# A change to a kernel

A Trainium2 kernel in Tile for eight cores. Each change is traced through the code before it is run; then its result is given, and at the end why.

## The inputs

From the reference program:

~~~python
kernel_name = 'mk_macaron_d1_jaxref_r8_aeec90'
_drawn_inputs = setup_float32
def setup_float32(seed: int=0):
    np.random.seed(seed)
    _w = jnp.asarray
    def _L0_attn_setup():
        import jax, jax.numpy as jnp
        import numpy as np
        B, L, D, P = (4, 512, 128, 32)
        EPS = 1e-08
        def _feature_map(x):
            return jax.nn.elu(x) + 1.0
        key = jax.random.key(0)
        kx, kq, kk, kv, kp = jax.random.split(key, 5)
        x = jax.random.normal(kx, (B, L, D), dtype=jnp.float32)
        scale = 1.0 / np.sqrt(D)
        Wq = jax.random.uniform(kq, (D, D), jnp.float32, -scale, scale)
        Wk = jax.random.uniform(kk, (D, D), jnp.float32, -scale, scale)
        Wv = jax.random.uniform(kv, (D, D), jnp.float32, -scale, scale)
        g = jax.random.normal(kp, (D, P), dtype=jnp.float32)
        proj, _ = jnp.linalg.qr(g, mode='reduced')
        return {'x': x, 'Wq': Wq, 'Wk': Wk, 'Wv': Wv, 'proj': proj}
    _L0_attn_in = _L0_attn_setup()
    def _L0_ffn_setup():
        import jax, jax.numpy as jnp
        import numpy as np
        D_MODEL = 128
        D_FF = 512
        N_EXPERTS = 4
        key = jax.random.key(0)
        ks = jax.random.split(key, 8)
        s_in = 1.0 / np.sqrt(D_MODEL)
        s_ff = 1.0 / np.sqrt(D_FF)
        x = jax.random.normal(ks[0], (4, 256, D_MODEL), dtype=jnp.float32)
        W1 = jax.random.uniform(ks[1], (N_EXPERTS, D_MODEL, D_FF), jnp.float32, -s_in, s_in)
        b1 = jax.random.uniform(ks[2], (N_EXPERTS, D_FF), jnp.float32, -s_in, s_in)
        W2 = jax.random.uniform(ks[3], (N_EXPERTS, D_FF, D_MODEL), jnp.float32, -s_ff, s_ff)
        b2 = jax.random.uniform(ks[4], (N_EXPERTS, D_MODEL), jnp.float32, -s_ff, s_ff)
        Wg = jax.random.uniform(ks[5], (D_MODEL, N_EXPERTS), jnp.float32, -s_in, s_in)
        bg = jax.random.uniform(ks[6], (N_EXPERTS,), jnp.float32, -s_in, s_in)
        return {'x': x, 'W1': W1, 'b1': b1, 'W2': W2, 'b2': b2, 'Wg': Wg, 'bg': bg}
    _L0_ffn_in = _L0_ffn_setup()
    _d = {'L0_attn_x': _L0_attn_in['x'], 'L0_attn_Wq': _L0_attn_in['Wq'], 'L0_attn_Wk': _L0_attn_in['Wk'], 'L0_attn_Wv': _L0_attn_in['Wv'], 'L0_attn_proj': _L0_attn_in['proj'], 'L0_ffn_W1': _L0_ffn_in['W1'], 'L0_ffn_b1': _L0_ffn_in['b1'], 'L0_ffn_W2': _L0_ffn_in['W2'], 'L0_ffn_b2': _L0_ffn_in['b2'], 'L0_ffn_Wg': _L0_ffn_in['Wg'], 'L0_ffn_bg': _L0_ffn_in['bg']}
    _x0 = _d['L0_attn_x']
    _d['L0_attn_x'] = jax.random.normal(jax.random.fold_in(jax.random.key(0), 1), (2, 2048, 128), dtype=_x0.dtype)
    del _x0
    return _d
def setup_float32(seed=0):
    import zlib
    import numpy as np
    out = dict(_drawn_inputs(seed))
    spreads = {}
    factors = {}
    for name, (base, spread) in spreads.items():
        noise = np.random.default_rng([zlib.crc32(name.encode()), seed]).standard_normal(out[name].shape)
        drawn = base * np.exp(spread * noise) if base else spread * noise
        out[name] = jnp.asarray(drawn.astype(out[name].dtype))
    for name, factor in factors.items():
        out[name] = (out[name] * factor).astype(out[name].dtype)
    return out
def setup_inputs():
    return {k: jnp.asarray(v).astype(jnp.bfloat16) for k, v in setup_float32(0).items()}
~~~

## The kernel

This version passes the check below.

~~~python
import numpy as np
import ml_dtypes
from concourse import bass, mybir
BF = mybir.dt.bfloat16
F32 = mybir.dt.float32
ALU = mybir.AluOpType
ACT = mybir.ActivationFunctionType
AX = mybir.AxisListType
PS = bass.MemoryType.PSUM
def input_shard_spec():
    return {"L0_attn_x": (None, ("core_a", "core_b", "hbm"), None)}
def _tables():
    ident = np.eye(128, dtype=np.float32)
    cen = np.eye(128, dtype=np.float32)
    cen[127, :] = -1.0
    cen[:, 127] = 0.0
    return np.concatenate([ident, cen], axis=1).astype(ml_dtypes.bfloat16)
def kernel(tc, ins, outs):
    nc = tc.nc
    out = outs[0]
    V, S, G, T = nc.vector, nc.scalar, nc.gpsimd, nc.tensor
    groups = [list(range(8))]
    with (
        tc.tile_pool(name="const", bufs=1) as cp,
        tc.tile_pool(name="work", bufs=2) as wp,
        tc.tile_pool(name="ps_y", bufs=1, space=PS) as py,
    ):
        ybank = [py.tile([128, 512], F32, name=f"ybank{i}") for i in range(2)]
        mbank = [py.tile([128, 512], F32, name=f"mbank{i}") for i in range(2)]
        hb = [py.tile([128, 1024], F32, name=f"hb{i}") for i in range(2)]
        ctr = {"y": 0, "m": 0, "h": 0}
        def hslot(n):
            ctr["h"] += 1
            return hb[ctr["h"] % 2][:, 0:n]
        cring = []
        def cslot():
            cring.append(cring.pop(0))
            return cring[-1][:, 0:512]
        def pmt(dt=F32):
            h = mbank[ctr["m"] % 2]
            ctr["m"] += 1
            return h[:] if dt == F32 else h[:].bitcast(BF)
        def yt():
            ctr["y"] += 1
            return ybank[ctr["y"] % 2][:, 0:256].rearrange("p (c d) -> p c d", c=2)
        tab_d = nc.inline_tensor(_tables(), name="tables")
        xin = cp.tile([128, 2, 2, 128], BF, name="xin")
        nc.sync.dma_start(out=xin[:, 0], in_=ins["L0_attn_x"][0].rearrange("(p c) d -> p c d", c=2))
        tab = cp.tile([128, 256], BF, name="tab")
        nc.sync.dma_start(out=tab[:], in_=tab_d[:, :])
        ident, cen = tab[:, 0:128], tab[:, 128:256]
        w1 = [cp.tile([128, 2, 512], BF, name=f"w1_{i}") for i in range(2)]
        w1p = cp.tile([128, 4, 512], BF, name="w1p")
        nc.sync.dma_start(out=w1[0][:], in_=ins["L0_ffn_W1"][0:2].rearrange("e d f -> d e f"))
        nc.sync.dma_start(out=xin[:, 1], in_=ins["L0_attn_x"][1].rearrange("(c p) d -> p c d", c=2))
        nc.sync.dma_start(out=w1[1][:], in_=ins["L0_ffn_W1"][2:4].rearrange("e d f -> d e f"))
        wsrc = cp.tile([128, 512], BF, name="wsrc")
        V.memset(wsrc[:], 0.0)
        actw = cp.tile([128, 8], F32, name="actw")
        S.activation(actw[:], wsrc[:, 0:8], ACT.Gelu)
        wgh = cp.tile([128, 2, 4], BF, name="wgh")
        V.memset(wgh[:], 0.0)
        xnT = [cp.tile([128, 256], BF, name=f"xnT{i}") for i in range(2)]
        for i in range(2):
            V.memset(xnT[i][:], 1.0)
        row0 = cp.tile([128, 128], BF, name="row0")
        V.memset(row0[:], 0.0)
        V.memset(row0[0:1], 1.0)
        b2r = cp.tile([128, 4, 128], BF, name="b2r")
        V.memset(b2r[:], 0.0)
        G.dma_start(out=w1p[127:128], in_=ins["L0_ffn_b1"][:, :].unsqueeze(0))
        wg = cp.tile([128, 4], BF, name="wg")
        nc.sync.dma_start(out=wg[:], in_=ins["L0_ffn_Wg"][:, :])
        nc.sync.dma_start(out=wgh[127:128, 0, :], in_=ins["L0_ffn_bg"][:].unsqueeze(0))
        b2b = cp.tile([128, 4, 128], BF, name="b2b")
        nc.sync.dma_start(out=b2b[:], in_=ins["L0_ffn_b2"][:, :].unsqueeze(0).broadcast_to([128, 4, 128]))
        w2 = [cp.tile([128, 2, 4, 128], BF, name=f"w2_{i}") for i in range(2)]
        nc.sync.dma_start(out=w2[0][:], in_=ins["L0_ffn_W2"][0:2].rearrange("e (p c) d -> p e c d", c=4))
        nc.sync.dma_start(out=b2r[0:1], in_=ins["L0_ffn_b2"][:, :].unsqueeze(0))
        nc.sync.dma_start(out=w2[1][:], in_=ins["L0_ffn_W2"][2:4].rearrange("e (p c) d -> p e c d", c=4))
        proj = cp.tile([128, 32], BF, name="proj")
        nc.sync.dma_start(out=proj[:], in_=ins["L0_attn_proj"][:, :])
        wqkv = cp.tile([128, 3, 128], BF, name="wqkv")
        for i, nm in enumerate(("Wk", "Wq", "Wv")):
            nc.sync.dma_start(out=wqkv[:, i], in_=ins["L0_attn_" + nm][:, :])
        mhalf = cp.tile([128, 2], F32, name="mhalf")
        G.memset(mhalf[:], -0.5)
        mone = cp.tile([128, 2], F32, name="mone")
        G.memset(mone[:], -1.0)
        rst = cp.tile([128, 2, 4], F32, name="rst")
        G.memset(rst[:], 1.0)
        G.memset(rst[:, :, 0:1], 0.0)
        kfp = [cp.tile([128, 2, 128], BF, name=f"kfp{i}") for i in range(2)]
        for i in range(2):
            V.memset(kfp[i][:], 0.0)
        def warm(n, cols=512, bank=None):
            p = hslot(512) if bank is None else bank[:]
            for _ in range(n):
                T.matmul(p[:, 0:cols], lhsT=wsrc[:, 0:128], rhs=wsrc[:, 0:cols], start=True, stop=True)
        def stats1(x):
            st = wp.tile([128, 2, 6], F32, name="st")
            for c in range(2):
                V.bn_stats(st[:, c], x[:, c])
            return st
        def aggr(st):
            mv = wp.tile([128, 2, 2], F32, name="mv")
            for c in range(2):
                V.bn_aggr(mv[:, c], st[:, c])
            return mv
        def rsq(mv, eng=V):
            ve = wp.tile([128, 2], F32, name="ve")
            eng.tensor_scalar(ve[:], mv[:, :, 1], 1e-5, None, ALU.add)
            rs = wp.tile([128, 2], F32, name="rs")
            G.tensor_tensor(rs[:], ve[:], mhalf[:], ALU.pow)
            return rs
        def stats2(st):
            mv = aggr(st)
            return mv, rsq(mv)
        def stats(x):
            return stats2(stats1(x))
        def apply(x, mv, rs):
            xn = wp.tile([128, 2, 128], BF, name="xn")
            for c in range(2):
                V.tensor_scalar(xn[:, c], x[:, c], mv[:, c, 0:1], rs[:, c : c + 1], ALU.subtract, ALU.mult)
            return xn
        def transposed(xn):
            pt = pmt(BF)
            for c in range(2):
                T.transpose(pt[:, c * 128 : (c + 1) * 128], xn[c][:] if isinstance(xn, list) else xn[:, c], ident)
            return pt[:, 0:256]
        def evac_xnT(b, pt):
            V.tensor_copy(xnT[b][0:127], pt[0:127])
        gs = {}
        def W1(b, e, defer=False):
            hp = hslot(1024)
            for fc in range(4):
                T.matmul(hp[:, fc * 256 : (fc + 1) * 256], lhsT=w1p[:, e, fc::4], rhs=xnT[b][:], start=(fc % 2 == 0), stop=True, skip_group_check=True)
            g = wp.tile([128, 4, 256], BF, name=f"g{e}")
            def act():
                S.activation(g[:].rearrange("p a b -> p (a b)"), hp, ACT.Gelu)
            gs[b, e] = g
            if defer:
                return act
            act()
        def gate_mm(b):
            lg = pmt()
            for i in range(2):
                for k in range(2):
                    T.matmul(lg[:, i * 4 : i * 4 + 4], lhsT=xnT[b][:, i * 128 : (i + 1) * 128], rhs=wgh[:, k], start=(k == 0), stop=(k == 1))
            return lg[:, 0:8].rearrange("p (c e) -> p c e", c=2)
        def gate_a(lv):
            mx = wp.tile([128, 2], F32, name="mx")
            V.tensor_reduce(mx[:], lv, AX.X, ALU.max)
            m1 = wp.tile([128, 2, 4], F32, name="m1")
            for i in range(2):
                V.tensor_scalar(m1[:, i], lv[:, i], mx[:, i : i + 1], 0.5, ALU.is_ge, ALU.mult)
            return m1
        def gate_b(m1):
            cum = wp.tile([128, 2, 4], F32, name="cum")
            f = lambda t: t.rearrange("p c e -> p (c e)")
            V.tensor_tensor_scan(f(cum[:]), f(rst[:]), f(m1[:]), 0.0, ALU.mult, ALU.add)
            return cum
        def gate_c(m1, cum):
            m = wp.tile([128, 2, 4], F32, name="m")
            V.scalar_tensor_tensor(m[:], cum[:], 0.5, m1[:], ALU.is_equal, ALU.mult)
            return m
        def gate_m(lv):
            m1 = gate_a(lv)
            return gate_c(m1, gate_b(m1))
        def ybias(yp, e, act):
            src = b2b[:, e].unsqueeze(1).broadcast_to([128, 2, 128])
            S.copy(yp, src) if act else V.tensor_copy(yp, src)
            return yp
        def ytile(bank):
            return bank[:, 0:256].rearrange("p (c d) -> p c d", c=2)
        def W2(b, e, bank=None, half=False, pre=None):
            if pre is not None:
                yp = pre
            else:
                yp = yt() if bank is None else ytile(bank)
            W2h(yp, b, e, 0, pre is None)
            if half:
                return yp, lambda: W2h(yp, b, e, 1)
            W2h(yp, b, e, 1)
            return yp
        def W2h(yp, b, e, c, bias=True):
            g = gs[b, e]
            if c == 0 and bias:
                T.matmul(yp, lhsT=row0[:], rhs=b2r[:, e].unsqueeze(1).broadcast_to([128, 2, 128]), start=True, stop=False, skip_group_check=True)
            for fc in range(4):
                T.matmul(
                    yp[:, c],
                    lhsT=g[:, fc, c * 128 : (c + 1) * 128],
                    rhs=w2[e // 2][:, e % 2, fc],
                    start=False,
                    stop=(c == 1 and fc == 3),
                    skip_group_check=True,
                )
        def comb1(yp, e, m, acc, y, c):
            V.scalar_tensor_tensor(y[:, c], yp[:, c], m[:, c, e : e + 1], acc[:, c], ALU.mult, ALU.add)
        def comb(yp, e, m, acc, y):
            for c in range(2):
                comb1(yp, e, m, acc, y, c)
        def subm(x, mv, act):
            xc = wp.tile([128, 2, 128], BF, name="xc")
            for c in range(2):
                if act:
                    S.activation(xc[:, c], x[:, c], ACT.Identity, bias=mv[:, c, 0:1], scale=-1.0)
                else:
                    V.tensor_scalar(xc[:, c], x[:, c], mv[:, c, 0:1], -1.0, ALU.subtract, ALU.mult)
            return xc
        def qkv(pt, act, v0=None):
            xT = wp.tile([128, 256], BF, name="xTa")
            if act:
                S.copy(xT[:], pt)
            else:
                V.tensor_copy(xT[:], pt)
            pp = pmt()
            kq = pp[:, 0:128].rearrange("p (s c k) -> p s c k", s=2, c=2)
            for c in range(2):
                T.matmul(kq[:, :, c, :], lhsT=xT[:, c * 128 : (c + 1) * 128], rhs=wall[:, 0:64].rearrange("p (s k) -> p s k", s=2), start=True, stop=True)
            vp = pmt()
            vp = [vp[:, 0:128] if v0 is None else v0, vp[:, 128:256]]
            for c in (1, 0):
                T.matmul(vp[c], lhsT=xT[:, c * 128 : (c + 1) * 128], rhs=wall[:, 64:192], start=True, stop=True)
            return pp, vp
        def feat_h(pp, rs, ex, mid=None):
            hs = wp.tile([128, 2, 2, 32], F32, name="hs")
            V.tensor_tensor(
                hs[:],
                pp[:, 0:128].rearrange("p (s c k) -> p s c k", s=2, c=2),
                rs[:].unsqueeze(1).unsqueeze(3).broadcast_to([128, 2, 2, 32]),
                ALU.mult,
            )
            hf = hs[:].rearrange("p s c k -> p (s c k)")
            rl = wp.tile([128, 2, 64], F32, name="rl")
            if ex:
                vv = mid()
                ek = wp.tile([128, 2, 64], F32, name="ek")
                S.activation(ek[:].rearrange("p s k -> p (s k)"), hf, ACT.Exp)
                V.tensor_scalar(rl[:].rearrange("p s k -> p (s k)"), hf, 0.0, None, ALU.max)
                return ek, rl, vv
            t = wp.tile([128, 128], F32, name="t")
            S.activation(t[:], hf, ACT.Tanh, scale=-0.5)
            G.tensor_scalar(rl[:].rearrange("p s k -> p (s k)"), hf, 0.0, -1.0, ALU.max, ALU.add)
            return t, rl
        def feat_e(t):
            V.tensor_scalar(t[:], t[:], 0.0, 1.0, ALU.max, ALU.add)
            ek = wp.tile([128, 2, 64], F32, name="ek")
            V.reciprocal(ek[:, 0], t[:, 0:64])
            return ek
        def feat_x(ek, t):
            V.reciprocal(ek[:, 1], t[:, 64:128])
        def feat_k(b, ek, rl):
            V.scalar_tensor_tensor(
                kfp[b][:, :, 0:32],
                ek[:, 0].rearrange("p (c k) -> p c k", c=2), 1.0 if b else 2.0,
                rl[:, 0].rearrange("p (c k) -> p c k", c=2), ALU.min if b else ALU.mult, ALU.add,
            )
        def vals(vp, rs, split=False):
            v = [wp.tile([128, 128], BF, name=f"v{c}") for c in range(2)]
            for c in (1, 0):
                if split and c == 0:
                    V.tensor_scalar(v[c][:], vp[c], rs[:, c : c + 1], None, ALU.mult)
                else:
                    S.mul(v[c][:], vp[c], rs[:, c : c + 1])
            return v
        def kvmm(b, v):
            kv = pmt()
            for c in range(2):
                T.matmul(kv[:, 0:128], lhsT=kfp[b][:, c], rhs=v[c][:], start=(c == 0), stop=(c == 1))
            return kv
        def kvsend(b, kv, act):
            kvs = wp.tile([32, 128], BF, name="kvs")
            if act:
                S.copy(kvs[:], kv[0:32, 0:128])
            else:
                V.tensor_copy(kvs[:], kv[0:32, 0:128])
            inc = cc.remote_dma_broadcast_einops(every[b][:], kvs[:], remote_sem=cc.sems[b], repeat="R (h p) f -> S (R p) h f", sizes={"h": 2})
            cc.wait_inc(cc.sems[b], inc, acquire=[every[b][:]])
        def qfeat(b, ek, rl):
            qf = wp.tile([128, 4, 16], BF, name="qf")
            V.scalar_tensor_tensor(qf[:].rearrange("p a k -> p (a k)"), ek[:, 1], 1.0 if b else 2.0, rl[:, 1], ALU.min if b else ALU.mult, ALU.add)
            return qf
        def qrep(qf):
            qr = wp.tile([128, 4, 8, 16], BF, name="qr")
            V.tensor_copy(qr[:], qf[:].unsqueeze(2).broadcast_to([128, 4, 8, 16]))
            return qr
        def zsum(qf):
            z = wp.tile([128, 2], F32, name="z")
            V.tensor_reduce(z[:], qf[:].rearrange("p (c h) k -> p c (h k)", c=2), AX.X, ALU.add)
            return z
        def zpool(z):
            G.tensor_scalar(z[:], z[:], 1e-8, None, ALU.add)
            G.tensor_tensor(z[:], z[:], mone[:], ALU.pow)
        def zeps(z):
            V.tensor_scalar(z[:], z[:], 1e-8, None, ALU.add)
        def zrec(z):
            V.reciprocal(z[:], z[:])
        def qtrans(qz, act):
            qT = wp.tile([128, 4, 128], BF, name="qT")
            pt = pmt(BF)
            for c in range(2):
                for h in range(2):
                    i = 2 * c + h
                    T.transpose(
                        pt[:, i * 128 : i * 128 + 128],
                        qz[:, i].rearrange("p r k -> p (r k)"),
                        ident,
                    )
            if act:
                S.copy(qT[:].rearrange("p a b -> p (a b)"), pt[:, 0:512])
            else:
                V.tensor_copy(qT[:].rearrange("p a b -> p (a b)"), pt[:, 0:512])
            return qT
        def attn_num(b, qT):
            nm = pmt()
            for c in range(2):
                for h in range(2):
                    T.matmul(nm[:, c * 128 : c * 128 + 128], lhsT=qT[:, 2 * c + h], rhs=every[b][:, h], start=(h == 0), stop=(h == 1))
            return nm[:, 0:256]
        def attn_add(nm, z, x, y, c):
            V.scalar_tensor_tensor(y[:, c], nm[:, c * 128 : (c + 1) * 128], z[:, c : c + 1], x[:, c], ALU.mult, ALU.add)
        def send_out(b):
            inc = cc.remote_dma_broadcast_einops(gat[:], x3[b][:].rearrange("p c d -> p (c d)"), remote_sem=cc.sems[2], repeat="R p f -> S p R f")
            cc.wait_inc(cc.sems[2], inc, acquire=[gat[:]])
            nc.sync.dma_start(out=out[b].rearrange("(r p c) d -> p r (c d)", r=8, c=2), in_=gat[:])
        def send_chunk(c):
            inc = cc.remote_dma_broadcast_einops(gac[c][:], x3[1][:, c], remote_sem=cc.sems[3 + c], repeat="R (p two) f -> S p R (two f)", sizes={"two": 2})
            cc.wait_inc(cc.sems[3 + c], inc, acquire=[gac[c][:]])
            nc.sync.dma_start(out=out[1].rearrange("(r c q two) d -> c q r (two d)", r=8, c=2, two=2)[c], in_=gac[c][:])
        def stats_c(x, c):
            st = wp.tile([128, 6], F32, name="stc")
            V.bn_stats(st[:], x[:, c])
            mv = wp.tile([128, 2], F32, name="mvc")
            V.bn_aggr(mv[:], st[:])
            ve = wp.tile([128, 1], F32, name="vec")
            G.tensor_scalar(ve[:], mv[:, 1:2], 1e-5, None, ALU.add)
            rs = wp.tile([128, 1], F32, name="rsc")
            G.tensor_tensor(rs[:], ve[:], mhalf[:, 0:1], ALU.pow)
            return mv, rs
        def apply_c(x, c, mv, rs):
            xn = wp.tile([128, 128], BF, name="xnc")
            V.tensor_scalar(xn[:], x[:, c], mv[:, 0:1], rs[:], ALU.subtract, ALU.mult)
            return xn
        def trans_c(xn, c):
            pt = pmt(BF)[:, 0:128]
            T.transpose(pt, xn[:], ident)
            return pt
        def evac_c(pt, c):
            V.tensor_copy(xnT[1][0:127, c * 128 : (c + 1) * 128], pt[0:127])
        yring = []
        def W1c(e, c):
            hp = cslot()
            for fc in range(4):
                T.matmul(hp[:, fc * 128 : (fc + 1) * 128], lhsT=w1p[:, e, fc::4], rhs=xnT[1][:, c * 128 : (c + 1) * 128], start=(fc == 0), stop=True, skip_group_check=True)
            g = wp.tile([128, 4, 128], BF, name=f"gc{e}")
            S.activation(g[:].rearrange("p a b -> p (a b)"), hp, ACT.Gelu)
            gs[1, e, c] = g
        def ypre(e, pre=True):
            yp = yring[0][:, 0:128]
            yring.append(yring.pop(0))
            if pre:
                V.tensor_copy(yp, b2b[:, e])
            return yp
        def W2c(yp, e, c, bias):
            if bias:
                T.matmul(yp, lhsT=row0[:], rhs=b2r[:, e], start=True, stop=False, skip_group_check=True)
            for fc in range(4):
                T.matmul(yp, lhsT=gs[1, e, c][:, fc], rhs=w2[e // 2][:, e % 2, fc], start=False, stop=(fc == 3), skip_group_check=True)
            return yp
        def combc(yp, e, m, c, y):
            V.scalar_tensor_tensor(y[:, c], yp, m[:, c, e : e + 1], x2[1][:, c], ALU.mult, ALU.add)
        def preload(fn):
            S.activation(actw[:], wsrc[:, 0:8], fn)
        x1 = [cp.tile([128, 2, 128], F32, name=f"x1_{b}") for b in range(2)]
        x2 = [cp.tile([128, 2, 128], F32, name=f"x2_{b}") for b in range(2)]
        x3 = [cp.tile([128, 2, 128], BF, name=f"x3_{b}") for b in range(2)]
        every = [cp.tile([128, 2, 128], BF, name=f"every{b}") for b in range(2)]
        gat = cp.tile([128, 8, 256], BF, name="gat")
        gac = [cp.tile([64, 8, 256], BF, name=f"gac{c}") for c in range(2)]
        wall = cp.tile([128, 192], BF, name="wall")
        def center(e, pw):
            T.matmul(pw, lhsT=cen, rhs=w1[e // 2][:, e % 2], start=True, stop=True)
        def fill(n):
            ctr["y"] += 1
            warm(n, bank=ybank[ctr["y"] % 2])
        def body():
            warm(5)
            warm(1, bank=ybank[1])
            mv0, rs0 = stats(xin[:, 0])
            xc0 = wp.tile([128, 2, 128], F32, name="xc0")
            for c in range(2):
                V.tensor_scalar(xc0[:, c], xin[:, 0, c], mv0[:, c, 0:1], None, ALU.subtract)
            pw = hslot(512)
            center(0, pw)
            xn0 = wp.tile([128, 2, 128], BF, name="xn")
            V.tensor_scalar(xn0[:, 0], xc0[:, 0], rs0[:, 0:1], None, ALU.mult)
            S.mul(xn0[:, 1], xc0[:, 1], rs0[:, 1:2])
            S.copy(w1p[0:127, 0], pw[0:127])
            pt0 = transposed(xn0)
            st1 = stats1(xin[:, 1])
            evac_xnT(0, pt0)
            mv1, rs1 = stats2(st1)
            yp0 = ybias(yt(), 0, False)
            pw = hslot(512)
            center(1, pw)
            S.copy(w1p[0:127, 1], pw[0:127])
            W1(0, 0)
            pg = pmt()
            T.matmul(pg[:, 0:4], lhsT=cen, rhs=wg[:], start=True, stop=True)
            yp1 = yt()
            center(2, ybank[0][:])
            V.tensor_copy(wgh[0:127, 0], pg[0:127, 0:4])
            V.tensor_tensor(wgh[0:127, 1], pg[0:127, 0:4], wgh[0:127, 0], ALU.subtract)
            V.tensor_copy(w1p[0:127, 2], ybank[0][0:127])
            xn1 = wp.tile([128, 2, 128], BF, name="xn")
            for c in range(2):
                G.tensor_scalar(xn1[:, c], xin[:, 1, c], mv1[:, c, 0:1], rs1[:, c : c + 1], ALU.subtract, ALU.mult)
            W1(0, 1)
            pw = pmt()
            center(3, pw)
            V.tensor_copy(w1p[0:127, 3], pw[0:127])
            m0 = gate_m(gate_mm(0))
            ybias(yp1, 1, True)
            W1(0, 2)
            y0 = W2(0, 0, pre=yp0)
            pt1 = transposed(xn1)
            evac_xnT(1, pt1)
            W1(0, 3)
            comb(y0, 0, m0, xin[:, 0], x1[0])
            yp2 = ybias(yt(), 2, False)
            y1 = W2(0, 1, pre=yp1)
            pq = pmt()
            for i in range(2):
                T.matmul(pq[:, i * 32 : i * 32 + 32], lhsT=wqkv[:, i], rhs=proj[:], start=True, stop=True)
            comb(y1, 1, m0, x1[0], x1[0])
            yp3 = ybias(yt(), 3, True)
            lg1 = gate_mm(1)
            W1(1, 0)
            y2 = W2(0, 2, pre=yp2)
            V.tensor_scalar(wall[:, 0:64], pq[:, 0:64], -1.0, None, ALU.mult)
            pv = pmt(BF)
            T.transpose(pv[:, 0:128], wqkv[:, 2], ident)
            ga = gate_a(lg1)
            comb1(y2, 2, m0, x1[0], x1[0], 0)
            gb = gate_b(ga)
            comb1(y2, 2, m0, x1[0], x1[0], 1)
            m1 = gate_c(ga, gb)
            y3 = W2(0, 3, pre=yp3)
            yp0 = ybias(yt(), 0, True)
            W1(1, 1)
            comb(y3, 3, m0, x1[0], x1[0])
            mv = aggr(stats1(x1[0]))
            xc = subm(x1[0], mv, False)
            rsA = rsq(mv)
            V.tensor_scalar(wall[:, 64:192], pv[:, 0:128], -1.0, None, ALU.mult)
            y0 = W2(1, 0, pre=yp0)
            yp1 = ybias(yt(), 1, True)
            W1(1, 2)
            yp2 = ybias(ytile(hb[ctr["h"] % 2]), 2, True)
            pt = transposed(xc)
            comb1(y0, 0, m1, xin[:, 1], x1[1], 0)
            y1, w2b = W2(1, 1, half=True, pre=yp1)
            pp, vp = qkv(pt, False)
            w2b()
            g13 = W1(1, 3, True)
            hb13 = hb[ctr["h"] % 2]
            comb1(y0, 0, m1, xin[:, 1], x1[1], 1)
            hA = feat_h(pp, rsA, False)
            v = vals(vp, rsA)
            g13()
            comb1(y1, 1, m1, x1[1], x1[1], 0)
            ek = feat_e(hA[0])
            rl = hA[1]
            y2 = W2(1, 2, pre=yp2)
            feat_k(0, ek, rl)
            kv = kvmm(0, v)
            feat_x(ek, hA[0])
            comb1(y1, 1, m1, x1[1], x1[1], 1)
            t2 = wp.tile([128, 2, 128], F32, name="t2")
            S.mul(t2[:, 0], y2[:, 0], m1[:, 0, 2:3])
            G.tensor_tensor(t2[:, 0], t2[:, 0], x1[1][:, 0], ALU.add)
            kvsend(0, kv, True)
            S.mul(t2[:, 1], y2[:, 1], m1[:, 1, 2:3])
            preload(ACT.Exp)
            G.tensor_tensor(t2[:, 1], t2[:, 1], x1[1][:, 1], ALU.add)
            qf = qfeat(0, ek, rl)
            y3 = W2(1, 3, hb13)
            qr = qrep(qf)
            z0 = zsum(qf)
            comb1(y3, 3, m1, t2, x1[1], 0)
            zpool(z0)
            comb1(y3, 3, m1, t2, x1[1], 1)
            qT0 = qtrans(qr, False)
            fill(2)
            nm = attn_num(0, qT0)
            mv = aggr(stats1(x1[1]))
            xc = subm(x1[1], mv, True)
            attn_add(nm, z0, x1[0], x2[0], 0)
            attn_add(nm, z0, x1[0], x2[0], 1)
            rsB = rsq(mv, G)
            fill(2)
            mvC, rsC = stats(x2[0])
            xcC = wp.tile([128, 128], F32, name="xcC")
            V.tensor_scalar(xcC[:], x2[0][:, 1], mvC[:, 1, 0:1], None, ALU.subtract)
            pt = transposed(xc)
            fill(1)
            pp, vp = qkv(pt, True, hslot(128))
            hB = feat_h(pp, rsB, True, lambda: vals(vp, rsB, True))
            v = hB[2]
            ek, rl = hB[:2]
            xn = [wp.tile([128, 128], BF, name=f"xnC{c}") for c in range(2)]
            V.tensor_scalar(xn[0][:], x2[0][:, 0], mvC[:, 0, 0:1], rsC[:, 0:1], ALU.subtract, ALU.mult)
            S.mul(xn[1][:], xcC[:], rsC[:, 1:2])
            preload(ACT.Gelu)
            fill(3)
            feat_k(1, ek, rl)
            qf = qfeat(1, ek, rl)
            pt = transposed(xn)
            kv = kvmm(1, v)
            evac_xnT(0, pt)
            kvsend(1, kv, False)
            yp0, yp1 = yt(), ybias(yt(), 1, True)
            W1(0, 0)
            qr = qrep(qf)
            z1 = zsum(qf)
            ybias(yp0, 0, False)
            zeps(z1)
            zrec(z1)
            qT1 = qtrans(qr, False)
            lg = gate_mm(0)
            W1(0, 1)
            nm = attn_num(1, qT1)
            W1(0, 2)
            ga = gate_a(lg)
            attn_add(nm, z1, x1[1], x2[1], 0)
            attn_add(nm, z1, x1[1], x2[1], 1)
            gb = gate_b(ga)
            stD = stats1(x2[1])
            m0 = gate_c(ga, gb)
            mvD, rsD = stats2(stD)
            y0 = W2(0, 0, pre=yp0)
            hB = hb[(ctr["h"]) % 2]
            W1(0, 3)
            comb(y0, 0, m0, x2[0], x2[0])
            yp3 = ybias(ytile(hB), 3, False)
            y1 = W2(0, 1, pre=yp1)
            xn = apply(x2[1], mvD, rsD)
            y2 = W2(0, 2)
            pt = transposed(xn)
            comb(y1, 1, m0, x2[0], x2[0])
            t2 = wp.tile([128, 128], F32, name="t2d")
            S.mul(t2[:], y2[:, 0], m0[:, 0, 2:3])
            S.copy(xnT[1][0:127], pt[0:127])
            G.tensor_tensor(t2[:], t2[:], x2[0][:, 0], ALU.add)
            y3 = W2(0, 3, pre=yp3)
            cring[:] = [hb[ctr["h"] % 2], mbank[1 - ctr["m"] % 2], ybank[ctr["y"] % 2]]
            yring[:] = [ybank[1 - ctr["y"] % 2], hB, mbank[ctr["m"] % 2]]
            W1c(0, 0)
            lg = gate_mm(1)
            comb1(y2, 2, m0, x2[0], x2[0], 1)
            V.scalar_tensor_tensor(x3[0][:, 0], y3[:, 0], m0[:, 0, 3:4], t2[:], ALU.mult, ALU.add)
            comb1(y3, 3, m0, x2[0], x3[0], 1)
            send_out(0)
            W1c(1, 0)
            W1c(2, 0)
            ga = gate_a(lg)
            yps = [ypre(0)]
            gb = gate_b(ga)
            yps.append(ypre(1))
            mb = gate_c(ga, gb)
            yps.append(ypre(2, False))
            seq = [(0, 0), (1, 0), (2, 0), (0, 1), (3, 0), (1, 1), (2, 1), (3, 1)]
            for i, (e, c) in enumerate(seq):
                if i + 3 < len(seq):
                    W1c(*seq[i + 3])
                yp = W2c(yps[i], e, c, i > 3 or i == 2)
                combc(yp, e, mb, c, x3[1] if e == 3 else x2[1])
                if i + 3 < len(seq):
                    yps.append(ypre(seq[i + 3][0], i == 0))
                if (e, c) == (3, 0):
                    send_chunk(0)
            send_chunk(1)
        E = mybir.EngineType
        shared = [t[:] for t in (*every, gat, *gac)]
        with (
            tc.manual_schedule(engines={E.PE, E.DVE, E.Activation, E.Pool}),
            tc.collective(replica_groups=groups, shared_outs=shared, sems=5) as cc,
        ):
            body()
~~~

## The check

Each version is built for the chip and then run in the instruction-level simulator with its race detector on. The run must end, and the outputs must be finite and agree with the reference within bounds. A version can fail by a data race, a semaphore race, a deadlock, NaN or inf, wrong values, a read of memory that it has not written, or a refusal by the build. The simulator fills memory that was never written with NaN and refuses most reads of bytes that still belong to an earlier tile. Tile gives a tile its slot at its first write; tiles of one tag take their slots in the order in which the code first writes them, while other ready work may be reordered; a deadlock over slots is found when the kernel is built.

## Change 1, to the kernel above

~~~diff
--- before.py
+++ after.py
@@ -282,10 +282,6 @@
             qf = wp.tile([128, 4, 16], BF, name="qf")
             V.scalar_tensor_tensor(qf[:].rearrange("p a k -> p (a k)"), ek[:, 1], 1.0 if b else 2.0, rl[:, 1], ALU.min if b else ALU.mult, ALU.add)
             return qf
-        def qrep(qf):
-            qr = wp.tile([128, 4, 8, 16], BF, name="qr")
-            V.tensor_copy(qr[:], qf[:].unsqueeze(2).broadcast_to([128, 4, 8, 16]))
-            return qr
         def zsum(qf):
             z = wp.tile([128, 2], F32, name="z")
             V.tensor_reduce(z[:], qf[:].rearrange("p (c h) k -> p c (h k)", c=2), AX.X, ALU.add)
@@ -297,21 +293,14 @@
             V.tensor_scalar(z[:], z[:], 1e-8, None, ALU.add)
         def zrec(z):
             V.reciprocal(z[:], z[:])
-        def qtrans(qz, act):
+        def qtrans(qf, bank=None):
+            pt = pmt(BF) if bank is None else bank[:, 0:512].bitcast(BF)
+            for i in range(4):
+                T.transpose(pt[:, i * 128 : i * 128 + 128], qf[:, i].unsqueeze(1).broadcast_to([128, 8, 16]), ident)
+            return pt[:, 0:512]
+        def qevac(pt):
             qT = wp.tile([128, 4, 128], BF, name="qT")
-            pt = pmt(BF)
-            for c in range(2):
-                for h in range(2):
-                    i = 2 * c + h
-                    T.transpose(
-                        pt[:, i * 128 : i * 128 + 128],
-                        qz[:, i].rearrange("p r k -> p (r k)"),
-                        ident,
-                    )
-            if act:
-                S.copy(qT[:].rearrange("p a b -> p (a b)"), pt[:, 0:512])
-            else:
-                V.tensor_copy(qT[:].rearrange("p a b -> p (a b)"), pt[:, 0:512])
+            V.tensor_copy(qT[:].rearrange("p a b -> p (a b)"), pt)
             return qT
         def attn_num(b, qT):
             nm = pmt()
@@ -435,30 +424,35 @@
             for i in range(2):
                 T.matmul(pq[:, i * 32 : i * 32 + 32], lhsT=wqkv[:, i], rhs=proj[:], start=True, stop=True)
             comb(y1, 1, m0, x1[0], x1[0])
-            yp3 = ybias(yt(), 3, True)
             lg1 = gate_mm(1)
             W1(1, 0)
             y2 = W2(0, 2, pre=yp2)
             V.tensor_scalar(wall[:, 0:64], pq[:, 0:64], -1.0, None, ALU.mult)
             pv = pmt(BF)
             T.transpose(pv[:, 0:128], wqkv[:, 2], ident)
-            ga = gate_a(lg1)
+            lv = lg1
+            mx = wp.tile([128, 2], F32, name="mx")
+            V.tensor_reduce(mx[:], lv, AX.X, ALU.max)
             comb1(y2, 2, m0, x1[0], x1[0], 0)
-            gb = gate_b(ga)
+            ga = wp.tile([128, 2, 4], F32, name="m1")
+            V.tensor_scalar(ga[:, 0], lv[:, 0], mx[:, 0:1], 0.5, ALU.is_ge, ALU.mult)
             comb1(y2, 2, m0, x1[0], x1[0], 1)
-            m1 = gate_c(ga, gb)
-            y3 = W2(0, 3, pre=yp3)
+            V.tensor_scalar(ga[:, 1], lv[:, 1], mx[:, 1:2], 0.5, ALU.is_ge, ALU.mult)
+            y3 = W2(0, 3)
             yp0 = ybias(yt(), 0, True)
             W1(1, 1)
             comb(y3, 3, m0, x1[0], x1[0])
-            mv = aggr(stats1(x1[0]))
+            st = stats1(x1[0])
+            gb = gate_b(ga)
+            mv = aggr(st)
             xc = subm(x1[0], mv, False)
+            m1 = gate_c(ga, gb)
             rsA = rsq(mv)
             V.tensor_scalar(wall[:, 64:192], pv[:, 0:128], -1.0, None, ALU.mult)
             y0 = W2(1, 0, pre=yp0)
             yp1 = ybias(yt(), 1, True)
             W1(1, 2)
-            yp2 = ybias(ytile(hb[ctr["h"] % 2]), 2, True)
+            hb12 = hb[ctr["h"] % 2]
             pt = transposed(xc)
             comb1(y0, 0, m1, xin[:, 1], x1[1], 0)
             y1, w2b = W2(1, 1, half=True, pre=yp1)
@@ -473,10 +467,11 @@
             comb1(y1, 1, m1, x1[1], x1[1], 0)
             ek = feat_e(hA[0])
             rl = hA[1]
-            y2 = W2(1, 2, pre=yp2)
+            y2 = W2(1, 2, hb12)
             feat_k(0, ek, rl)
             kv = kvmm(0, v)
             feat_x(ek, hA[0])
+            qf = qfeat(0, ek, rl)
             comb1(y1, 1, m1, x1[1], x1[1], 1)
             t2 = wp.tile([128, 2, 128], F32, name="t2")
             S.mul(t2[:, 0], y2[:, 0], m1[:, 0, 2:3])
@@ -485,16 +480,16 @@
             S.mul(t2[:, 1], y2[:, 1], m1[:, 1, 2:3])
             preload(ACT.Exp)
             G.tensor_tensor(t2[:, 1], t2[:, 1], x1[1][:, 1], ALU.add)
-            qf = qfeat(0, ek, rl)
             y3 = W2(1, 3, hb13)
-            qr = qrep(qf)
+            pq0 = qtrans(qf)
             z0 = zsum(qf)
+            zpool(z0)
+            qT0 = qevac(pq0)
             comb1(y3, 3, m1, t2, x1[1], 0)
-            zpool(z0)
             comb1(y3, 3, m1, t2, x1[1], 1)
-            qT0 = qtrans(qr, False)
+            fill(1)
+            nm = attn_num(0, qT0)
             fill(2)
-            nm = attn_num(0, qT0)
             mv = aggr(stats1(x1[1]))
             xc = subm(x1[1], mv, True)
             attn_add(nm, z0, x1[0], x2[0], 0)
@@ -521,14 +516,14 @@
             kv = kvmm(1, v)
             evac_xnT(0, pt)
             kvsend(1, kv, False)
+            pq1 = qtrans(qf, hb[ctr["h"] % 2])
+            qT1 = qevac(pq1)
             yp0, yp1 = yt(), ybias(yt(), 1, True)
             W1(0, 0)
-            qr = qrep(qf)
             z1 = zsum(qf)
             ybias(yp0, 0, False)
             zeps(z1)
             zrec(z1)
-            qT1 = qtrans(qr, False)
             lg = gate_mm(0)
             W1(0, 1)
             nm = attn_num(1, qT1)
~~~

### Trace

**1. The diff, hunk by hunk.**
- `qrep` goes, and with it tag `qr` and its V copy.
- `qtrans` now transposes `qf[:, i].unsqueeze(1).broadcast_to([128, 8, 16])` straight from `qf`, into `pmt(BF)` or a given bank. `qevac` does the copy to `qT`.
- First FFN: the `yp3` prefill goes and `W2(0, 3)` uses its own bias matmul. `gate_a(lg1)` is inlined and spread out (tags `mx`, `m1`). `gate_b` and `gate_c` move later. The `yp2` prefill in `hb` becomes `W2(1, 2, hb12)`.
- Block 0 attention: `qfeat` moves earlier, `zpool` moves earlier, and one `fill(2)` becomes `fill(1)`, `attn_num`, `fill(2)`.
- Block 1 attention: transposes go to `hb[ctr["h"] % 2]` right after `kvsend(1, ...)`, and one `pmt` call disappears.

**2. The broadcast transpose: values.** Output row r·16+k of block i must hold `qf[p, i, k]`. The old `qr[:, i]` of shape [8, 16] held `qf[p, i, k]` for every r, flattened as `(r k)`. The new pattern has steps 0 and 1 with counts 8 and 16, so 128 columns in the same order. The values agree.

**3. The broadcast transpose: legality.** The operand keeps partitions in dim 0 with step one row, and the later dims (0×8, 1×16) are element steps along the partition. The Trainium skill's SBUF page describes an operand as a start address and step/count pairs with the partitions in dim 0, and this fits. The code already uses a zero-step moving operand in `rhs=b2r[:, e].unsqueeze(1).broadcast_to(...)`, but that is not this operand position. Whether the builder's `transpose` takes a three-dimensional input is not in the printed lines. The output is 128 partitions by 128 bf16, unit step and even length, so each element lands at its own address. This remains the one open point.

**4. PSUM extents of the new transposes.** `bank[:, 0:512].bitcast(BF)` gives 1024 bf16. Columns 0 to 511 are used, 1024 bytes, within the first bank of `hb`. `qevac` reads exactly those 512, all written by four transposes of 128.

**5. Is `hb[ctr["h"] % 2]` free in block 1?** Its last tenant is `hslot(128)`, handed to `qkv` as `v0`. `vals(vp, rsB, True)` reads it on V inside `feat_h`, before `pq1` in the code. `hslot` advances first, so `W1(0, 0)` takes the other `hb`. `W1(0, 1)` overwrites this one, after `qevac(pq1)` has been written in the code. Both orders are ordinary dependencies on a tile, which Tile tracks.

**6. Do the transposes damage written-bits in `hb`?** A 2-byte transpose clears the bank's bits and sets none of its own. The next writer is `W1(0, 1)`, whose `start=(fc % 2 == 0)` clears each bank and whose odd `fc` then overwrites clear columns. Bits are set again over 0:1024. The later prefill `yp3 = ybias(ytile(hB), 3, False)` goes to the `hb` of `W1(0, 2)`, also freshly set. Accumulation onto the prefill works.

**7. `W2(0, 3)` without a prefill.** The old `yt()` for `yp3` had no other `yt()` between it and `W2(0, 3)`, so the bank is the same. It is the bank of y1, whose `comb` precedes. The bias matmul has `start=True` over 256 columns, then eight matmuls with `start=False` accumulate. `row0` has 1.0 in partition 0 only; `b2r` is zeroed and its row 0 loaded. Bits stay set on 0:256, which is what the next `ybias(yt(), ...)` on this bank needs.

**8. `W2(1, 2, hb12)`.** `hb12` is taken after `W1(1, 2)` and before `W1(1, 3, True)`, so it names the slot of `W1(1, 2)`. Its Gelu reads it before y2 in the code. The bias matmul does not read `g`, but it overwrites bytes that Gelu reads, and that write-after-read is tracked. `hb13` is the other tile.

**9. Inlined gate.** `mx` is written before both `tensor_scalar` calls. `ga[:, 0]` and `ga[:, 1]` are both written before `gate_b(ga)`. `gate_c` gives `m1` before its first use, `comb1(y0, 0, m1, ...)`. Is the bank of `lg1` overwritten early? The `pmt` calls run pq on A, lg1 on B, pv on A, pt on B. The last read of `lg1` precedes pt in the code. Tags `m1`, `cum`, `m`, `st` and `mv` have two slots each, and every third allocation comes after the last reader of the first. No slot cycle forms.

**10. Moved `qfeat`, `zpool`.** `qfeat(0, ...)` reads `ek[:, 1]`, written by `feat_x` on the line above, and `rl`, written by G in `feat_h`. `zpool(z0)` follows `zsum(qf)`, and `attn_add` comes later. PE waits for `qf` on V, then V waits for PE in `qevac`. PE's preceding `W2(1, 3, hb13)` needs only `g13()`, already issued on the Scalar queue. Every wait points backwards in program order, so no loop arises.

**11. Counter parity for `m`.** In block 0 the order kv, pq0, nm is unchanged: nm reuses kv's bank after `S.copy(kvs...)`. In block 1 there is one call fewer: pt A, kv B, lg A, nm B, next pt A. The write of lg follows `evac_xnT(0, pt)`, nm follows the `kvs` copy, and the final pt follows `gate_a(lg)`. The rings use `mbank[1 - ctr["m"] % 2]` and its partner, relative to the counter. `ypre(2, False)` on that bank is paired with a bias matmul at `i == 2`, so stale bits there do not matter.

**12. Counter parity for `y`.** There is one more `fill`, so the ybanks swap roles from there on. At the first `fill(1)` both ybanks have been combined already (y0 and y1), and y2 and y3 sit in `hb`. The fills write 512 columns with `start=True`, leaving all bits set in both banks before `yp0` and `yp1`. `ybank[ctr["y"] % 2]` and its partner in the rings follow the swap. The absolute names `ybank[0]` and `ybank[1]` occur only at the start.

**13. Removed names.** `qr`, `qrep` and the old two-argument `qtrans` have no remaining caller; both calls use the new form. SBUF use shrinks.

**14. Weighing.** No data, bit, slot or order fault was found. The riskiest new access is the zero-step transpose input, whose pattern keeps the partitions in dim 0 and whose `[128, 8, 16]` count matches 128 output partitions. Next is the transpose into `hb`, closed by the `vals` read before it and the restart in `W1(0, 1)` after it. The forecast is a pass, with a build refusal of the three-dimensional transpose input as the residual doubt.

Verdict before the run: it passes the check (chance of passing: 84 in 100).

### Result

The version was refused by the build.

~~~text
AssertionError: matmul: the stationary operand (lhsT) lowers to [[64, 128], [0, 8], [1, 16]], which must be a [K, M] pattern with exactly one free dimension (got 3 dims including the partition dim); slice or rearrange lhsT so its free dims merge (the compiler back end: "RHS AP can only have one free dimension")
~~~

## Trying a fix

The builder refuses the input of `T.transpose` in `qtrans`, which it takes as the stationary operand: exactly one free dimension is allowed. `qf[:, i].unsqueeze(1).broadcast_to([128, 8, 16])` gives the printed pattern: row step 4·16 = 64 over 128 partitions, then step 0 count 8 and step 1 count 16. Steps 0 and 1 cannot merge, so two free dimensions remain. The change set this off by dropping `qrep`, whose output had contiguous (r k) columns that merged into [1, 128]. Step 3 left this point open. The repair materialises the eight copies before the transpose, since output partitions come from stationary columns. `qtrans` is the one place that serves both calls, so the copy goes there. Other zero-step patterns on TensorE are moving operands, and `w1p[:, e, fc::4]` has one free dimension.

~~~diff
--- before.py
+++ after.py
@@ -295,7 +295,9 @@
             V.reciprocal(z[:], z[:])
         def qtrans(qf, bank=None):
+            qr = wp.tile([128, 4, 8, 16], BF, name="qr")
+            V.tensor_copy(qr[:], qf[:].unsqueeze(2).broadcast_to([128, 4, 8, 16]))
             pt = pmt(BF) if bank is None else bank[:, 0:512].bitcast(BF)
             for i in range(4):
-                T.transpose(pt[:, i * 128 : i * 128 + 128], qf[:, i].unsqueeze(1).broadcast_to([128, 8, 16]), ident)
+                T.transpose(pt[:, i * 128 : i * 128 + 128], qr[:, i].rearrange("p r k -> p (r k)"), ident)
             return pt[:, 0:512]
         def qevac(pt):
~~~

Each `qr[:, i]` is 128 adjacent bf16 and merges to one free dimension, in the form the passing kernel used. Tag `qr` again takes two slots of 1024 bytes per partition, as before, with only two tiles. The V copy precedes the PE transposes and `qevac`, so no wait loop forms. The remaining doubt is what the first refusal hid, chiefly the sliced bitcast of `hb` in block 1 and the changed bank order; both look sound. Chance of passing: 88 in 100.

The patched version passed the check.

The run confirms the diagnosis: once `qr` holds the eight copies and its columns merge, the version passes, with the transposes into `hb` in block 1 included (the patched version was not run on a chip). The patch cures the fault. It gives up one part of the change, the dropped V copy and its tag `qr`, for both calls; the moved `qfeat` and `zpool`, the gate and the dropped prefills stay.

## Why change 1 failed

The Trainium skill's TensorE page gives a matmul as `lhsT.T @ rhs` and a transpose as `out = in.T @ identity`, so the data of a transpose is the stationary operand. That it may have only one free dimension comes from the message. Two free dimensions merge when the outer step equals the inner count times the inner step; a zero step over several elements does not. Before the change, `qz[:, i].rearrange("p r k -> p (r k)")` read a materialised `qr`, whose steps 16 and 1 merged.

On a chip. The build refuses this version, so no program exists and nothing reaches a chip.

The trace in hindsight. Step 3 stopped short. It set the pattern against the general operand form, "the later dims (0×8, 1×16) are element steps along the partition", noted that `rhs=b2r[:, e].unsqueeze(1).broadcast_to(...)` "is not this operand position", and left the question open; step 14 kept it only as "residual doubt" and forecast a pass, which was wrong.

The printed lines gave more. Every other stationary operand has one free dimension: `w1p[:, e, fc::4]`, `row0[:]`, `qT[:, 2 * c + h]`. Among the operands of `T.matmul` and `T.transpose` in the version before the change, broadcasts with several free dimensions occur only as `rhs`. The removed `rearrange` before the transpose was a second sign that the shape mattered.

Step 2 is right about values, which do not decide legality. Steps 4 to 6, on the transposes into `hb`, and steps 11 and 12, on the `pmt` order and the extra `fill`, hold on recount, and the patched version keeps those lines, apart from the input of the transposes, and passes.

To carry over. When a change replaces a materialised copy by a broadcast view in `T.transpose` or as `lhsT`, write out the step and count pairs and check that the free dimensions merge into one; a zero step over several elements does not merge, though a view of that kind is accepted as `rhs` in this kernel.
